# Two-layer graph attention block with layer norms and a residual

A Trainium2 kernel in raw Bass, and a series of changes to it. Each change is traced through the code, then its result is given.

The kernel walks batch elements in pairs; each pair has four slots, layer 0 for both elements and then layer 1 for both, and `run_slots` unrolls the first and last slots around a loop. Five engines each run their own program: the sync engine loads and stores, TensorE does projections, scores, context and transposes, and ScalarE, VectorE and GpSimd evacuate, mask, normalise and finish. Each matmul operand is split into a rounded `hi` part and a `lo` remainder, and three passes accumulate their products in PSUM. Most buffers are single or doubled by element parity, so reuse is guarded by explicit semaphore waits and each engine's program order. Most awaited values come from `Slot.done` and its variants, which turn a slot's position into a running total of increments.

## The inputs

The reference program's inputs, by name, type and shape:

~~~text
x: float32 [32, 256, 384]
adj: float32 [32, 256, 256]
L0_gnn_W_left: float32 [2, 384, 384]
L0_gnn_W_right: float32 [2, 384, 384]
L0_gnn_W_lin: float32 [2, 384, 384]
L0_gnn_b_lin: float32 [2, 384]
L0_gnn_ln_a: float32 [2, 384]
L0_gnn_ln_b: float32 [2, 384]
~~~

## The kernel

This version passes the check below.

~~~python
from contextlib import ExitStack
import concourse.bass as bass
from concourse import mybir
F32 = mybir.dt.float32
F32R = mybir.dt.float32r
ALU = mybir.AluOpType
ACT = mybir.ActivationFunctionType
P = 128
PAIR = 2
PHASES = 4
LN_EPS = 1e-3
SUM_EPS = 1e-10
OUT_EPS = 1e-5
PASSES = (("hi", "hi"), ("lo", "hi"), ("hi", "lo"))
class Slot:
    def __init__(self, pair, phase):
        self.pair, self.phase = pair, phase
        self.parity = phase % PAIR
        self.layer = phase // PAIR
        self.batch = pair * PAIR + self.parity
    @staticmethod
    def count(n):
        if isinstance(n, int):
            return max(n, 0)
        assert n.min_val > 0
        return n
    def shift(self, d):
        return Slot(self.pair + (self.phase + d) // PHASES, (self.phase + d) % PHASES)
    def done(self, per_slot, k):
        n = self.pair * (PHASES * per_slot) + (self.phase * per_slot + k)
        return self.count(n)
    def done_batch(self, per_batch, k):
        n = self.pair * (PAIR * per_batch) + (self.parity * per_batch + k)
        return self.count(n)
    def done_own(self, per, k):
        n = self.pair * per + k
        return self.count(n)
def build(nc, x, adj, w_left, w_right, w_lin, b_lin, ln_a, ln_b, out):
    B, S, H = x.shape
    L = w_left.shape[0]
    NS, NH = S // P, H // P
    assert S == 2 * P and H == 3 * P and L == 2 and B % PAIR == 0
    PAIRS = B // PAIR
    TEMPER = float(H) ** 0.5
    SCORES = 3 * P
    HL = H + 2
    WARM_UP = 28
    TILE = 32
    QUARTERS = P // TILE
    DDOF = (H / (H - 1.0)) ** 0.5
    with ExitStack() as ctx:
        def sb(name, shape, dt=F32):
            return ctx.enter_context(nc.sbuf_tensor(name, shape, dt))
        def bank(name, shape):
            return ctx.enter_context(nc.psum_tensor(name, shape, F32))
        def sem(name):
            return ctx.enter_context(nc.semaphore(name))
        def parts(name, shape):
            return {"hi": sb(name + "_hi", shape, F32R), "lo": sb(name + "_lo", shape, F32R)}
        wr = parts("wr", [P, L, NH, H])
        wl = parts("wl", [P, L, NH, H])
        wt = parts("wt", [P, L, NH, H])
        w_stage = sb("w_stage", [P, 3, NH, H])
        b_row = sb("b_row", [P, L, H])
        a_row = sb("a_row", [P, H])
        c_row = sb("c_row", [P, H])
        a_col = sb("a_col", [P, NH])
        c_col = sb("c_col", [P, NH])
        ident = sb("ident", [P, P])
        later = sb("later", [P, NS, P])
        not_later = sb("not_later", [P, NS, P])
        warm = sb("warm", [P, 1])
        half = sb("half", [P, NS])
        neg_half = sb("neg_half", [P, NS])
        x_tiles = sb("x_tiles", [P, PAIR, NH, S])
        x_t = sb("x_t", [P, PAIR, NH, S])
        x_res = sb("x_res", [P, PAIR, NS, H])
        adj_stage = sb("adj_stage", [P, PAIR, NS, S])
        adj_tiles = sb("adj_tiles", [P, PAIR, NS, S])
        mask = sb("mask", [P, PAIR, NS, SCORES])
        adj_t = sb("adj_t", [P, PAIR, NS, S])
        ht = parts("ht", [P, PAIR, NH, S])
        hl = parts("hl", [P, PAIR, NS, HL])
        y = sb("y", [P, PAIR, NS, H])
        h_full = sb("h_full", [P, NH, S])
        g = parts("g", [P, NH, 2 * S])
        hl_full = sb("hl_full", [P, NS, H])
        masked = sb("masked", [P, NS, SCORES])
        expd = sb("expd", [P, NS, S])
        p_full = sb("p_full", [P, NS, S])
        pt = parts("pt", [P, NS, S])
        z = sb("z", [P, NS, H])
        stats = sb("stats", [P, NS, 6])
        moments = sb("moments", [P, NS, 2])
        sum_eps = sb("sum_eps", [P, NS])
        std = sb("std", [P, NS])
        denom = sb("denom", [P, NS])
        inv_std = sb("inv_std", [P, NS])
        shift = sb("shift", [P, NS])
        out_stats = sb("out_stats", [P, NS, 6])
        out_moments = sb("out_moments", [P, NS, 2])
        out_var = sb("out_var", [P, PAIR, NS])
        out_inv = sb("out_inv", [P, PAIR, NS])
        out_mean = sb("out_mean", [P, PAIR, NS])
        out_shift = sb("out_shift", [P, PAIR, NS])
        proj = [bank(f"proj{c}", [P, 2 * S]) for c in range(NH)]
        score = [bank(f"score{j}", [P, 2 * S]) for j in range(NS)]
        ctx_ps = bank("ctx_ps", [P, NS, 2 * S])
        tr = bank("tr", [P, 2 * S])
        tr_bank = [tr[:, 0:S], ctx_ps[:, 0, 0:S], ctx_ps[:, 1, 0:S]]
        lin_bank = [[score[1][:, 0:H], ctx_ps[:, 0, 0:H], ctx_ps[:, 1, 0:H]], [proj[c][:, 0:H] for c in range(NH)]]
        w_loaded = [[sem(f"w{l}{n}_loaded") for n in ("right", "left", "lin")] for l in range(L)]
        bias_loaded = sem("bias_loaded")
        rows_loaded = sem("rows_loaded")
        x_loaded = [sem(f"x_loaded{p}") for p in range(PAIR)]
        adj_loaded = [sem(f"adj_loaded{p}") for p in range(PAIR)]
        adj_tiles_loaded = [sem(f"adj_tiles_loaded{p}") for p in range(PAIR)]
        x_res_loaded = [sem(f"x_res_loaded{p}") for p in range(PAIR)]
        stored = [sem(f"stored{p}") for p in range(PAIR)]
        stored_half = sem("stored_half")
        last_y = sem("last_y")
        last_half_ready = sem("last_half_ready")
        consts_ready = sem("consts_ready")
        ident_filled = sem("ident_filled")
        ones_ready = sem("ones_ready")
        wt_done = sem("wt_done")
        wt_hi_ready = sem("wt_hi_ready")
        wt_lo_ready = sem("wt_lo_ready")
        w_hi_ready = sem("w_hi_ready")
        w_lo_ready = sem("w_lo_ready")
        ht_hi_ready = sem("ht_hi_ready")
        ht_lo_ready = sem("ht_lo_ready")
        g_done = sem("g_done")
        g_hi_ready = sem("g_hi_ready")
        g_lo_ready = sem("g_lo_ready")
        hl_done = sem("hl_done")
        hl_full_ready = sem("hl_full_ready")
        hl_hi_ready = sem("hl_hi_ready")
        hl_lo_ready = sem("hl_lo_ready")
        score_done = sem("score_done")
        masked_ready = sem("masked_ready")
        summed_ready = sem("summed_ready")
        exp_ready = sem("exp_ready")
        p_full_ready = sem("p_full_ready")
        p_hi_ready = sem("p_hi_ready")
        p_lo_ready = sem("p_lo_ready")
        ctx_done = sem("ctx_done")
        stats_ready = sem("stats_ready")
        sum_ready = sem("sum_ready")
        moments_ready = sem("moments_ready")
        std_ready = sem("std_ready")
        denom_ready = sem("denom_ready")
        inv_ready = sem("inv_ready")
        shift_ready = sem("shift_ready")
        normed_ready = sem("normed_ready")
        x_t_ready = sem("x_t_ready")
        adj_t_ready = sem("adj_t_ready")
        mask_ready = sem("mask_ready")
        transposed = sem("transposed")
        h_full_ready = sem("h_full_ready")
        weighted_ready = sem("weighted_ready")
        scaled_ready = sem("scaled_ready")
        rectified_ready = sem("rectified_ready")
        resid_ready = sem("resid_ready")
        out_stats_ready = sem("out_stats_ready")
        out_moments_ready = sem("out_moments_ready")
        out_var_ready = sem("out_var_ready")
        out_inv_ready = sem("out_inv_ready")
        out_shift_ready = sem("out_shift_ready")
        out_ready = sem("out_ready")
        def element(dram, b):
            size = dram.shape[1] * dram.shape[2]
            flat = dram.rearrange("b s h -> (b s h)")[bass.ds(b * size, size)]
            return flat.rearrange("(n p h) -> p n h", p=P, h=dram.shape[2])
        def tiles(dram, b, to, quarter):
            size = dram.shape[1] * dram.shape[2]
            flat = dram.rearrange("b s h -> (b s h)")[bass.ds(b * size, size)]
            rows = flat.rearrange("(t r k q c) -> q r k t c", r=TILE, q=QUARTERS, c=TILE, k=dram.shape[2] // P)
            return (to[quarter * TILE:(quarter + 1) * TILE].rearrange("r k (t c) -> r k t c", c=TILE),
                    rows[quarter])
        def ahead(eng, dram, b, *counts):
            for value in (b * (dram.shape[1] * dram.shape[2] * 4), *counts):
                if not isinstance(value, int):
                    eng.to_reg(value)
        block = ctx.enter_context(nc.Block())
        def run_slots(eng, slot, first, last):
            first()
            for phase in (0, 1):
                slot(Slot(0, phase), at_start=(phase == 0), at_end=False)
            with eng.Fori(0, PAIRS - 1) as pair:
                for phase in (2, 3):
                    slot(Slot(pair, phase), at_start=False, at_end=False)
                for phase in (0, 1):
                    slot(Slot(pair + 1, phase), at_start=False, at_end=False)
            for phase in (2, 3):
                slot(Slot(PAIRS - 1, phase), at_start=False, at_end=(phase == 3))
            last()
        LAST = Slot(PAIRS - 1, PHASES - 1)
        @block.sync
        def _(sp):
            def load_x(b, p, quarters=range(QUARTERS)):
                for quarter in quarters:
                    sp.dma_start(*tiles(x, b, x_tiles[:, p], quarter)).then_inc(x_loaded[p], 16)
            def load_adj(b, p):
                for quarter in range(QUARTERS):
                    sp.dma_start(*tiles(adj, b, adj_tiles[:, p], quarter)).then_inc(adj_tiles_loaded[p], 16)
                sp.dma_start(adj_stage[:, p], element(adj, b)).then_inc(adj_loaded[p], 16)
            def load_w(l, n, w):
                sp.dma_start(w_stage[:, n], w[l].rearrange("(k p) h -> p k h", p=P)).then_inc(w_loaded[l][n], 16)
            def first():
                load_x(0, 0, range(NS))
                load_w(0, 0, w_right)
                load_w(0, 2, w_lin)
                load_adj(0, 0)
                load_x(1, 1)
                for l in range(L):
                    sp.dma_start(b_row[:, l, :], b_lin[l].partition_broadcast(P)).then_inc(bias_loaded, 16)
                sp.wait_ge(wt_done, NH)
                load_w(1, 2, w_lin)
                for n, w in enumerate((w_right, w_left)):
                    sp.wait_ge(w_lo_ready, (n + 1) * NH)
                    load_w(1, n, w)
                load_adj(1, 1)
                sp.dma_start(a_col[:, :], ln_a[0].rearrange("(k p) -> p k", p=P),
                             allow_slow_non_contiguous=True).then_inc(rows_loaded, 16)
                sp.dma_start(c_col[:, :], ln_b[0].rearrange("(k p) -> p k", p=P),
                             allow_slow_non_contiguous=True).then_inc(rows_loaded, 16)
                sp.dma_start(a_row[:, :], ln_a[1].partition_broadcast(P)).then_inc(rows_loaded, 16)
                sp.dma_start(c_row[:, :], ln_b[1].partition_broadcast(P)).then_inc(rows_loaded, 16)
            def store(s):
                ahead(sp, out, s.batch, s.done_batch(NS, NS))
                sp.wait_ge(out_ready, s.done_batch(NS, NS))
                sp.dma_start(element(out, s.batch), y[:, s.parity]).then_inc(stored[s.parity], 16)
            def load_residual(s):
                ahead(sp, x, s.batch, s.done_own(16, 0))
                sp.wait_ge(stored[s.parity], s.done_own(16, 0))
                sp.dma_start(x_res[:, s.parity], element(x, s.batch)).then_inc(x_res_loaded[s.parity], 16)
            def load_next(s):
                ahead(sp, x, s.batch + PAIR, s.done_batch(1, 1))
                ahead(sp, adj, s.batch + PAIR)
                sp.wait_ge(x_t_ready, s.done_batch(1, 1))
                sp.wait_ge(mask_ready, s.done_batch(1, 1))
                load_x(s.batch + PAIR, s.parity)
                load_adj(s.batch + PAIR, s.parity)
            first()
            for phase in (0, 1):
                load_next(Slot(0, phase))
                load_residual(Slot(0, phase))
            with sp.Fori(0, PAIRS - 2) as pair:
                for phase in (0, 1):
                    load_next(Slot(pair + 1, phase))
                    store(Slot(pair, phase))
                    load_residual(Slot(pair + 1, phase))
            for phase in (0, 1):
                store(Slot(PAIRS - 2, phase))
                load_residual(Slot(PAIRS - 1, phase))
            store(LAST.shift(-1))
            sp.wait_ge(last_half_ready, 1)
            sp.dma_start(out[LAST.batch, P:S], y[:, LAST.parity, 1]).then_inc(stored_half, 16)
            sp.wait_ge(stored[0], 16 * PAIRS)
            sp.wait_ge(stored[1], 16 * (PAIRS - 1))
            sp.wait_ge(stored_half, 2 * 16)
        @block.tensor
        def _(pe):
            def transpose_lin(l, blocks):
                pe.wait_ge(w_loaded[l][2], 16)
                for k in blocks:
                    if l == 0:
                        pass
                    elif k < NS:
                        pe.wait_ge(hl_full_ready, k + 1)
                    else:
                        pe.wait_ge(g_lo_ready, k + 1)
                    for o in range(NH):
                        last = nc.tensor.transpose(lin_bank[l][k][:, o * P:(o + 1) * P],
                                                   w_stage[:, 2, o, k * P:(k + 1) * P], ident[:, :])
                    last.then_inc(wt_done, 1)
            def transpose_z(s):
                pe.wait_ge(normed_ready, s.shift(-2).done(NS, NS))
                pe.wait_ge(h_full_ready, s.done_batch(NH, 1 - NH))
                for k in range(NH):
                    for i in range(NS):
                        last = nc.tensor.transpose(tr_bank[k][:, i * P:(i + 1) * P],
                                                   z[:, i, k * P:(k + 1) * P], ident[:, :])
                    last.then_inc(transposed, 1)
            def project(s, c):
                if c < NS:
                    pe.wait_ge(hl_full_ready, s.done(NS, c + 1 - NS))
                if s.phase == 1 and isinstance(s.pair, int):
                    pe.wait_ge(wt_lo_ready, NH + c + 1)
                for w, at in ((wr, 0), (wl, S)):
                    for k in range(NH):
                        for n, (a, b) in enumerate(PASSES):
                            if c == 0 and at == 0 and n == 0:
                                pe.wait_ge(ht_hi_ready, s.done(NH, k + 1))
                            if c == 0 and n < 2:
                                part_ready = w_hi_ready if a == "hi" else w_lo_ready
                                pe.wait_ge(part_ready, (2 * s.layer + at // S) * NH + k + 1)
                            if c == 0 and at == 0 and n == 2:
                                pe.wait_ge(ht_lo_ready, s.done(NH, k + 1))
                            last = nc.tensor.matmul(proj[c][:, at:at + S],
                                                    w[a][:, s.layer, k, c * P:(c + 1) * P],
                                                    ht[b][:, s.parity, k, :],
                                                    start=(k == 0 and n == 0), stop=(k == NH - 1 and n == 2))
                last.then_inc(g_done, 1)
            def linear(s, i):
                pe.wait_ge(g_lo_ready, s.done(NH, i + 1))
                for k in range(NH):
                    if i == 0:
                        pe.wait_ge(wt_lo_ready, NH * s.layer + k + 1)
                    for n, (a, b) in enumerate(PASSES):
                        last = nc.tensor.matmul(proj[i][:, 0:H], ht[a][:, s.parity, k, i * P:(i + 1) * P],
                                                wt[b][:, s.layer, k, :],
                                                start=(k == 0 and n == 0), stop=(k == NH - 1 and n == 2))
                last.then_inc(hl_done, 1)
            def scores(s, j):
                if j == 0:
                    pe.wait_ge(g_lo_ready, s.done(NH, NH))
                pe.wait_ge(masked_ready, s.done(NS, j + 1 - NS))
                for k in range(NH):
                    for n, (a, b) in enumerate(PASSES):
                        last = nc.tensor.matmul(score[j][:, 0:SCORES], ht[a][:, s.parity, k, j * P:(j + 1) * P],
                                                g[b][:, k, j * P:j * P + SCORES],
                                                start=(k == 0 and n == 0), stop=(k == NH - 1 and n == 2))
                last.then_inc(score_done, 1)
            def context(s):
                pe.wait_ge(hl_lo_ready, s.done(NS, NS))
                pe.wait_ge(normed_ready, s.done(NS, 0))
                nxt = s.shift(1)
                if s is not LAST and nxt.layer == 1:
                    pe.wait_ge(h_full_ready, nxt.done_batch(NH, NH))
                for j in range(NS):
                    pe.wait_ge(p_lo_ready, s.done(NS, j + 1))
                    for i in range(NS):
                        q = i if j == 0 else 1 - i
                        for n, (a, b) in enumerate(PASSES):
                            wide = HL if b == "hi" else H
                            last = nc.tensor.matmul(ctx_ps[:, i, 0:wide], pt[a][:, j, q * P:(q + 1) * P],
                                                    hl[b][:, s.parity, j, 0:wide],
                                                    start=(j == 0 and n == 0), stop=(j == NS - 1 and n == 2))
                        if j == NS - 1:
                            last.then_inc(ctx_done, 1)
            def slot(s, at_start, at_end):
                prev, nxt = s.shift(-1), s.shift(1)
                project(s, 0)
                project(s, 1)
                if at_start:
                    transpose_lin(0, range(NH))
                if not at_start:
                    context(prev)
                project(s, 2)
                linear(s, 0)
                if not at_end and nxt.layer == 1:
                    transpose_z(nxt)
                linear(s, 1)
                if at_start:
                    transpose_lin(1, (0,))
                scores(s, 0)
                if at_start:
                    transpose_lin(1, (1, 2))
                scores(s, 1)
            def first():
                pe.wait_ge(consts_ready, 1)
                for _ in range(WARM_UP):
                    nc.tensor.transpose(tr[:, 0:P], ident[:, :], ident[:, :])
                pe.wait_ge(ones_ready, PAIR * NS)
            def last():
                context(LAST)
            run_slots(pe, slot, first, last)
        @block.scalar
        def _(act):
            def take_w(l, n):
                w = (wr, wl)[n]
                act.wait_ge(w_loaded[l][n], 16)
                for k in range(NH):
                    nc.scalar.copy(w["hi"][:, l, k], w_stage[:, n, k]).then_inc(w_hi_ready, 1)
            def take_lin(l, blocks):
                for k in blocks:
                    act.wait_ge(wt_done, NH * l + k + 1)
                    nc.scalar.copy(wt["hi"][:, l, k, :], lin_bank[l][k]).then_inc(wt_hi_ready, 1)
            def take_h(s):
                act.wait_ge(score_done, s.done(NS, -NS))
                for k in range(NH):
                    if s.layer == 0:
                        act.wait_ge(x_t_ready, s.done_batch(1, 1))
                        nc.scalar.copy(ht["hi"][:, s.parity, k, :], x_t[:, s.parity, k, :]).then_inc(ht_hi_ready, 1)
                    else:
                        act.wait_ge(transposed, s.done_batch(NH, k + 1))
                        nc.scalar.activation(ht["hi"][:, s.parity, k, :], tr_bank[k], ACT.Relu,
                                             bias=c_col[:, k:k + 1],
                                             scale=a_col[:, k:k + 1]).then_inc(ht_hi_ready, 1)
                        act.wait_ge(ht_lo_ready, s.done(NH, k + 1 - NH))
                        nc.scalar.activation(h_full[:, k, :], tr_bank[k], ACT.Relu, bias=c_col[:, k:k + 1],
                                             scale=a_col[:, k:k + 1]).then_inc(h_full_ready, 1)
            def take_g(s, c):
                act.wait_ge(g_done, s.done(NH, c + 1))
                act.wait_ge(score_done, s.done(NS, 0))
                nc.scalar.copy(g["hi"][:, c, :], proj[c][:, :]).then_inc(g_hi_ready, 1)
            def take_hl(s, i):
                act.wait_ge(hl_full_ready, s.done(NS, i + 1))
                act.wait_ge(ctx_done, s.done(NS, -NS))
                nc.scalar.copy(hl["hi"][:, s.parity, i, 0:H], hl_full[:, i, :]).then_inc(hl_hi_ready, 1)
            def exponent(s, j):
                act.wait_ge(summed_ready, s.done(NS, j + 1))
                act.wait_ge(p_full_ready, s.done(NS, j + 1 - NS))
                nc.scalar.activation(expd[:, j, :], masked[:, j, 0:S], ACT.Exp,
                                     scale=1.0 / TEMPER).then_inc(exp_ready, 1)
            def normalise(s):
                if s.layer == 0:
                    act.wait_ge(transposed, s.done_batch(NH, 0))
                else:
                    act.wait_ge(x_res_loaded[s.parity], s.done_own(16, 16))
                for i in range(NS):
                    act.wait_ge(shift_ready, s.done(NS, i + 1))
                    nc.scalar.activation(z[:, i, :] if s.layer == 0 else y[:, s.parity, i, :], ctx_ps[:, i, 0:H],
                                         ACT.Identity, bias=shift[:, i:i + 1],
                                         scale=inv_std[:, i:i + 1]).then_inc(normed_ready, 1)
            def rectify(s):
                for i in range(NS):
                    yi = y[:, s.parity, i, :]
                    act.wait_ge(scaled_ready, s.done_batch(NS, i + 1))
                    nc.scalar.activation(yi, yi, ACT.Relu).then_inc(rectified_ready, 1)
            def finish_block(s, i):
                nc.scalar.activation(y[:, s.parity, i, :], y[:, s.parity, i, :], ACT.Identity,
                                     bias=out_shift[:, s.parity, i:i + 1],
                                     scale=out_inv[:, s.parity, i:i + 1]).then_inc(out_ready, 1)
            def finish(s):
                act.wait_ge(out_shift_ready, s.done_batch(1, 1))
                for i in range(NS):
                    finish_block(s, i)
            def slot(s, at_start, at_end):
                prev, before, nxt = s.shift(-1), s.shift(-2), s.shift(1)
                output_before = before.layer == 1 and not (isinstance(s.pair, int) and s.pair == 0)
                if not at_start:
                    exponent(prev, 1)
                take_g(s, 0)
                if output_before:
                    rectify(before)
                if at_start:
                    take_lin(0, range(NH))
                take_g(s, 1)
                if isinstance(s.pair, int) and s.pair == 0 and s.phase == 1:
                    take_w(1, 1)
                    act.wait_ge(rows_loaded, 4 * 16)
                if output_before and s.phase == 1:
                    finish(before.shift(-1))
                if not at_start and prev.layer == 0:
                    normalise(prev)
                take_g(s, 2)
                if not at_start and prev.layer == 1:
                    normalise(prev)
                if not at_end:
                    take_h(nxt)
                take_hl(s, 0)
                take_hl(s, 1)
                if at_start:
                    take_lin(1, (0,))
                exponent(s, 0)
                if output_before and s.phase == 1:
                    finish(before)
                if at_start:
                    take_lin(1, (1, 2))
                    take_w(1, 0)
            def first():
                for quarter in range(NS, QUARTERS):
                    act.dma_start(*tiles(x, 0, x_tiles[:, 0], quarter)).then_inc(x_loaded[0], 16)
                act.dma_start(w_stage[:, 1], w_left[0].rearrange("(k p) h -> p k h", p=P)).then_inc(w_loaded[0][1], 16)
                act.wait_ge(consts_ready, 1)
                nc.scalar.copy(warm[:, :], ident[:, 0:1])
                take_h(Slot(0, 0))
                for n in range(2):
                    take_w(0, n)
            def last():
                exponent(LAST, 1)
                rectify(LAST.shift(-1))
                finish(LAST.shift(-1))
                act.wait_ge(out_shift_ready, LAST.done_batch(1, 1))
                finish_block(LAST, 0)
                act.wait_ge(out_ready, LAST.done_batch(NS, 1))
                act.dma_start(out[LAST.batch, 0:P], y[:, LAST.parity, 0]).then_inc(stored_half, 16)
            run_slots(act, slot, first, last)
        @block.vector
        def _(dve):
            def split_w(l, n):
                w = (wr, wl)[n]
                for k in range(NH):
                    dve.wait_ge(w_hi_ready, (2 * l + n) * NH + k + 1)
                    if l == 1:
                        dve.wait_ge(w_lo_ready, 3 * NH)
                    nc.vector.tensor_tensor(w["lo"][:, l, k], w_stage[:, n, k], w["hi"][:, l, k].bitcast(F32),
                                            ALU.subtract).then_inc(w_lo_ready, 1)
            def split_lin(l, blocks):
                for k in blocks:
                    dve.wait_ge(wt_hi_ready, NH * l + k + 1)
                    nc.vector.tensor_tensor(wt["lo"][:, l, k, :], lin_bank[l][k], wt["hi"][:, l, k, :].bitcast(F32),
                                            ALU.subtract).then_inc(wt_lo_ready, 1)
            def transpose_x(s):
                dve.wait_ge(x_loaded[s.parity], s.done_own(16 * QUARTERS, 16 * QUARTERS))
                nc.vector.transpose(x_t[:, s.parity].rearrange("p k s -> p (k s)"),
                                    x_tiles[:, s.parity].rearrange("p k s -> p (k s)")).then_inc(x_t_ready, 1)
            def transpose_adj(s):
                dve.wait_ge(adj_tiles_loaded[s.parity], s.done_own(16 * QUARTERS, 16 * QUARTERS))
                for j in range(NS):
                    for n in range(NS):
                        i = n if j == 0 else 1 - n
                        nc.vector.transpose(adj_t[:, s.parity, j, n * P:(n + 1) * P],
                                            adj_tiles[:, s.parity, j, i * P:(i + 1) * P]).then_inc(adj_t_ready, 1)
            def split_h(s):
                for k in range(NH):
                    hi, lo = (ht[a][:, s.parity, k, :] for a in ("hi", "lo"))
                    if s.layer == 1:
                        dve.wait_ge(h_full_ready, s.done_batch(NH, k + 1))
                    dve.wait_ge(ht_hi_ready, s.done(NH, k + 1))
                    nc.vector.tensor_tensor(lo, h_full[:, k, :] if s.layer else x_t[:, s.parity, k, :], hi.bitcast(F32),
                                            ALU.subtract).then_inc(ht_lo_ready, 1)
            def split_g(s, c):
                dve.wait_ge(g_hi_ready, s.done(NH, c + 1))
                nc.vector.tensor_tensor(g["lo"][:, c, :], proj[c][:, :], g["hi"][:, c, :].bitcast(F32),
                                        ALU.subtract).then_inc(g_lo_ready, 1)
            def add_bias(s, i):
                dve.wait_ge(hl_done, s.done(NS, i + 1))
                dve.wait_ge(hl_lo_ready, s.done(NS, i + 1 - NS))
                nc.vector.tensor_tensor(hl_full[:, i, :], proj[i][:, 0:H], b_row[:, s.layer, :],
                                        ALU.add).then_inc(hl_full_ready, 1)
            def mask_scores(s, j):
                dve.wait_ge(score_done, s.done(NS, j + 1))
                dve.wait_ge(mask_ready, s.done_batch(1, 1))
                dve.wait_ge(exp_ready, s.done(NS, j + 1 - NS))
                nc.vector.tensor_tensor(masked[:, j, :], score[j][:, 0:SCORES], mask[:, s.parity, j, :],
                                        ALU.mult).then_inc(masked_ready, 1)
                dve.wait_ge(masked_ready, s.done(NS, j + 1))
                nc.vector.tensor_tensor(masked[:, j, 0:P], masked[:, j, 0:P], masked[:, j, 2 * P:3 * P],
                                        ALU.add).then_inc(summed_ready, 1)
            def weigh(s, j):
                dve.wait_ge(exp_ready, s.done(NS, j + 1))
                nc.vector.tensor_tensor(p_full[:, j, :], expd[:, j, :], adj_t[:, s.parity, j, :],
                                        ALU.mult).then_inc(p_full_ready, 1)
            def take_p(s, j):
                dve.wait_ge(p_full_ready, s.done(NS, j + 1))
                dve.wait_ge(ctx_done, s.done(NS, 0))
                nc.vector.tensor_copy(pt["hi"][:, j, :], p_full[:, j, :]).then_inc(p_hi_ready, 1)
            def split_p(s, j):
                dve.wait_ge(p_hi_ready, s.done(NS, j + 1))
                nc.vector.tensor_tensor(pt["lo"][:, j, :], p_full[:, j, :], pt["hi"][:, j, :].bitcast(F32),
                                        ALU.subtract).then_inc(p_lo_ready, 1)
            def norm_scalars(s):
                for i in range(NS):
                    dve.wait_ge(ctx_done, s.done(NS, i + 1))
                    nc.vector.bn_stats(stats[:, i, :], ctx_ps[:, i, 0:H]).then_inc(stats_ready, 1)
                    dve.wait_ge(stats_ready, s.done(NS, i + 1))
                    nc.vector.tensor_scalar(sum_eps[:, i:i + 1], ctx_ps[:, i, H:H + 1], LN_EPS, LN_EPS * SUM_EPS,
                                            ALU.mult, ALU.add).then_inc(sum_ready, 1)
                    nc.vector.bn_aggr(moments[:, i, :], stats[:, i, :]).then_inc(moments_ready, 1)
                if s is LAST:
                    centre(s)
                for i in range(NS):
                    dve.wait_ge(sum_ready, s.done(NS, i + 1))
                    dve.wait_ge(std_ready, s.done(NS, i + 1))
                    nc.vector.scalar_tensor_tensor(denom[:, i:i + 1], std[:, i:i + 1], DDOF, sum_eps[:, i:i + 1],
                                                   ALU.mult, ALU.add).then_inc(denom_ready, 1)
                    dve.wait_ge(denom_ready, s.done(NS, i + 1))
                    nc.vector.reciprocal(inv_std[:, i:i + 1], denom[:, i:i + 1]).then_inc(inv_ready, 1)
                    if s is not LAST:
                        dve.wait_ge(inv_ready, s.done(NS, i + 1))
                        nc.vector.scalar_tensor_tensor(shift[:, i:i + 1], moments[:, i, 0:1], -1.0,
                                                       inv_std[:, i:i + 1], ALU.mult,
                                                       ALU.mult).then_inc(shift_ready, 1)
            def centre(s):
                dve.wait_ge(moments_ready, s.done(NS, NS))
                dve.wait_ge(x_res_loaded[s.parity], s.done_own(16, 16))
                for i in range(NS):
                    nc.vector.scalar_tensor_tensor(y[:, s.parity, i, :], ctx_ps[:, i, 0:H], moments[:, i, 0:1],
                                                   a_row[:, :], ALU.subtract, ALU.mult).then_inc(last_y, 1)
            def scale(s):
                for i in range(NS):
                    yi = y[:, s.parity, i, :]
                    dve.wait_ge(inv_ready, s.done(NS, i + 1))
                    dve.wait_ge(last_y, i + 1)
                    nc.vector.scalar_tensor_tensor(yi, yi, inv_std[:, i:i + 1], c_row[:, :], ALU.mult,
                                                   ALU.add).then_inc(last_y, 1)
            def add_residual(s):
                for i in range(NS):
                    yi = y[:, s.parity, i, :]
                    dve.wait_ge(last_y, NS + i + 1)
                    nc.vector.scalar_tensor_tensor(yi, yi, 0.0, x_res[:, s.parity, i, :], ALU.max,
                                                   ALU.add).then_inc(resid_ready, 1)
            def measure(s, i):
                dve.wait_ge(resid_ready, s.done_batch(NS, i + 1))
                nc.vector.bn_stats(out_stats[:, i, :], y[:, s.parity, i, :]).then_inc(out_stats_ready, 1)
            def out_variance(s):
                for i in range(NS):
                    nc.vector.bn_aggr(out_moments[:, i, :], out_stats[:, i, :]).then_inc(out_moments_ready, 1)
                dve.wait_ge(out_moments_ready, s.done_batch(NS, NS))
                nc.vector.tensor_scalar(out_var[:, s.parity, :], out_moments[:, :, 1], OUT_EPS, None,
                                        ALU.add).then_inc(out_var_ready, 1)
                nc.vector.tensor_copy(out_mean[:, s.parity, :], out_moments[:, :, 0]).then_inc(out_var_ready, 1)
            def out_scalars(s):
                dve.wait_ge(out_inv_ready, s.done_batch(1, 1))
                nc.vector.scalar_tensor_tensor(out_shift[:, s.parity, :], out_mean[:, s.parity, :], -1.0,
                                               out_inv[:, s.parity, :], ALU.mult,
                                               ALU.mult).then_inc(out_shift_ready, 1)
            def slot(s, at_start, at_end):
                prev, before, nxt = s.shift(-1), s.shift(-2), s.shift(1)
                output_before = before.layer == 1 and not (isinstance(s.pair, int) and s.pair == 0)
                if not at_start:
                    mask_scores(prev, 1)
                    weigh(prev, 0)
                    take_p(prev, 0)
                    weigh(prev, 1)
                    split_p(prev, 0)
                    take_p(prev, 1)
                    split_p(prev, 1)
                split_g(s, 0)
                if at_start:
                    split_lin(0, range(NH))
                if s.layer == 0:
                    transpose_adj(s)
                split_g(s, 1)
                if output_before and s.phase == 1:
                    out_scalars(before.shift(-1))
                if not at_start:
                    norm_scalars(prev)
                if isinstance(s.pair, int) and s.pair == 0 and s.phase == 1:
                    split_w(1, 1)
                if at_start:
                    transpose_x(nxt)
                split_g(s, 2)
                more = s.phase == PAIR and not (isinstance(s.pair, int) and s.pair == PAIRS - 1)
                if more:
                    transpose_x(s.shift(2))
                if at_start:
                    dve.wait_ge(bias_loaded, L * 16)
                add_bias(s, 0)
                if output_before:
                    for i in range(NS):
                        measure(before, i)
                if more:
                    transpose_x(s.shift(3))
                if output_before:
                    dve.wait_ge(out_stats_ready, before.done_batch(NS, NS))
                add_bias(s, 1)
                if not at_end:
                    split_h(nxt)
                if output_before and s.phase == 1:
                    out_variance(before)
                if at_start:
                    split_lin(1, (0,))
                mask_scores(s, 0)
                if output_before and s.phase == 0:
                    out_variance(before)
                if output_before and s.phase == 1:
                    out_scalars(before)
                if at_start:
                    split_lin(1, (1, 2))
            def first():
                ones = [hl["hi"][:, p, i, H:HL].bitcast(F32) for p in range(PAIR) for i in range(NS)]
                for t in ones:
                    nc.vector.memset(t, 1.0).then_inc(ones_ready, 1)
                transpose_x(Slot(0, 0))
                split_h(Slot(0, 0))
                for n in range(2):
                    split_w(0, n)
            def last():
                before = LAST.shift(-1)
                dve.wait_ge(rows_loaded, 4 * 16)
                mask_scores(LAST, 1)
                weigh(LAST, 0)
                take_p(LAST, 0)
                weigh(LAST, 1)
                split_p(LAST, 0)
                take_p(LAST, 1)
                split_p(LAST, 1)
                for i in range(NS):
                    measure(before, i)
                dve.wait_ge(out_stats_ready, before.done_batch(NS, NS))
                out_variance(before)
                norm_scalars(LAST)
                out_scalars(before)
                scale(LAST)
                add_residual(LAST)
                for i in range(NS):
                    measure(LAST, i)
                dve.wait_ge(out_stats_ready, LAST.done_batch(NS, NS))
                out_variance(LAST)
                out_scalars(LAST)
                dve.wait_ge(out_shift_ready, LAST.done_batch(1, 1))
                yi = y[:, LAST.parity, 1, :]
                nc.vector.tensor_scalar(yi, yi, out_inv[:, LAST.parity, 1:2], out_shift[:, LAST.parity, 1:2],
                                        ALU.mult, ALU.add).then_inc(last_half_ready, 1)
            run_slots(dve, slot, first, last)
        @block.gpsimd
        def _(pool):
            def deviation(s):
                for i in range(NS):
                    pool.wait_ge(moments_ready, s.done(NS, i + 1))
                    pool.wait_ge(denom_ready, s.done(NS, i + 1 - NS))
                    nc.gpsimd.tensor_tensor(std[:, i:i + 1], moments[:, i, 1:2], half[:, i:i + 1],
                                            ALU.pow).then_inc(std_ready, 1)
            def out_deviation(s):
                pool.wait_ge(out_var_ready, s.done_batch(2, 2))
                nc.gpsimd.tensor_tensor(out_inv[:, s.parity, :], out_var[:, s.parity, :], neg_half[:, :],
                                        ALU.pow).then_inc(out_inv_ready, 1)
            def add_residual(s, i):
                yi = y[:, s.parity, i, :]
                pool.wait_ge(rectified_ready, s.done_batch(NS, i + 1))
                nc.gpsimd.tensor_tensor(yi, yi, x_res[:, s.parity, i, :], ALU.add).then_inc(resid_ready, 1)
            def split_hl(s, i):
                pool.wait_ge(hl_hi_ready, s.done(NS, i + 1))
                nc.gpsimd.tensor_tensor(hl["lo"][:, s.parity, i, 0:H], hl_full[:, i, :],
                                        hl["hi"][:, s.parity, i, 0:H].bitcast(F32),
                                        ALU.subtract).then_inc(hl_lo_ready, 1)
            def make_mask(s):
                m, a, at = mask[:, s.parity], adj_stage[:, s.parity], adj_t[:, s.parity]
                pool.wait_ge(adj_t_ready, s.done_batch(4, 4))
                pool.wait_ge(adj_loaded[s.parity], s.done_own(16, 16))
                pool.wait_ge(masked_ready, s.done(NS, -NS))
                diagonal = a.rearrange("p n (m q) -> p (n m) q", q=P)[:, 0::NS + 1, :]
                nc.gpsimd.tensor_tensor(m[:, :, 0:P], diagonal, later[:, :, :], ALU.mult)
                nc.gpsimd.tensor_tensor(m[:, :, 2 * P:3 * P], at[:, :, 0:P], not_later[:, :, :], ALU.mult)
                nc.gpsimd.tensor_copy(m[:, 0, P:2 * P], a[:, 0, P:2 * P])
                nc.gpsimd.tensor_copy(m[:, 1, P:2 * P], at[:, 1, P:2 * P]).then_inc(mask_ready, 1)
            def scale(s, i):
                yi = y[:, s.parity, i, :]
                pool.wait_ge(rows_loaded, 4 * 16)
                pool.wait_ge(normed_ready, s.done(NS, i + 1))
                nc.gpsimd.tensor_tensor(yi, yi, a_row[:, :], ALU.mult).then_inc(weighted_ready, 1)
                pool.wait_ge(weighted_ready, s.done_batch(NS, i + 1))
                nc.gpsimd.tensor_tensor(yi, yi, c_row[:, :], ALU.add).then_inc(scaled_ready, 1)
            def slot(s, at_start, at_end):
                prev, before = s.shift(-1), s.shift(-2)
                output = not at_start and prev.layer == 1
                output_before = before.layer == 1 and not (isinstance(s.pair, int) and s.pair == 0)
                if output_before:
                    for i in range(NS):
                        add_residual(before, i)
                if not at_start:
                    deviation(prev)
                if s.layer == 0:
                    make_mask(s)
                for i in range(NS):
                    if i == 1 and output_before and s.phase == 1:
                        out_deviation(before)
                    split_hl(s, i)
                    if output:
                        scale(prev, i)
                if output_before and s.phase == 0:
                    out_deviation(before)
                if at_start:
                    for k in range(NH):
                        pool.wait_ge(w_hi_ready, 2 * NH + k + 1)
                        nc.gpsimd.tensor_tensor(wr["lo"][:, 1, k], w_stage[:, 0, k], wr["hi"][:, 1, k].bitcast(F32),
                                                ALU.subtract).then_inc(w_lo_ready, 1)
            def first():
                nc.gpsimd.memset(ident[:, :], 1.0).then_inc(ident_filled, 1)
                pool.wait_ge(ident_filled, 1)
                nc.gpsimd.affine_select(out=ident[:, :], in_=ident[:, :], pattern=[[-1, P]], compare_op=ALU.is_equal,
                                        fill=0.0, base=0, channel_multiplier=1).then_inc(consts_ready, 1)
                nc.gpsimd.memset(half[:, :], 0.5)
                nc.gpsimd.memset(neg_half[:, :], -0.5)
                nc.gpsimd.memset(later[:, :, :], 1.0).then_inc(ident_filled, 1)
                nc.gpsimd.memset(not_later[:, :, :], 1.0).then_inc(ident_filled, 1)
                pool.wait_ge(ident_filled, 3)
                for j in range(NS):
                    nc.gpsimd.affine_select(out=later[:, j, :], in_=later[:, j, :], pattern=[[1, P]],
                                            compare_op=ALU.is_gt, fill=0.0, base=0,
                                            channel_multiplier=-1).then_inc(consts_ready, 1)
                    nc.gpsimd.affine_select(out=not_later[:, j, :], in_=not_later[:, j, :], pattern=[[-1, P]],
                                            compare_op=ALU.is_ge, fill=0.0, base=0,
                                            channel_multiplier=1).then_inc(consts_ready, 1)
                pool.wait_ge(consts_ready, 1 + 2 * NS)
            def last():
                for i in range(NS):
                    add_residual(LAST.shift(-1), i)
                out_deviation(LAST.shift(-1))
                deviation(LAST)
                out_deviation(LAST)
            run_slots(pool, slot, first, last)
_INS = ["x", "adj", "L0_gnn_W_left", "L0_gnn_W_right", "L0_gnn_W_lin", "L0_gnn_b_lin", "L0_gnn_ln_a", "L0_gnn_ln_b"]
def kernel(**inputs):
    import numpy as _np
    import concourse.bacc as _bacc
    from concourse import mybir as _mybir
    from concourse.bass_utils import run_bass_kernel_spmd as _run
    nc = _bacc.Bacc("TRN2", target_bir_lowering=False, num_devices=1)
    arrays, args = {}, []
    for name in _INS:
        a = _np.ascontiguousarray(inputs[name])
        arrays[f"in_{name}"] = a
        args.append(nc.dram_tensor(f"in_{name}", a.shape, _mybir.dt.from_np(a.dtype), kind="ExternalInput").ap())
    out = nc.dram_tensor("out_0", inputs["x"].shape, _mybir.dt.float32, kind="ExternalOutput").ap()
    build(nc, *args, out)
    r = _run(nc, [arrays], core_ids=[0])
    return r.results[0]["out_0"]
~~~

## The check

Each version is built for the chip and then run in the instruction-level simulator with its race detector on. The run must end, and the outputs must be finite and agree with the reference within bounds. A version can fail by a data race (a PSUM bank conflict among them), a semaphore race, a deadlock, NaN or inf, wrong values, a read of memory that it has not written, or a refusal by the build. The simulator fills memory that was never written with NaN and refuses most reads of bytes that still belong to an earlier tile.

## Change 1, to the kernel above

~~~diff
--- before.py
+++ after.py
@@ -44,7 +44,6 @@
     TEMPER = float(H) ** 0.5
     SCORES = 3 * P
     HL = H + 2
-    WARM_UP = 28
     TILE = 32
     QUARTERS = P // TILE
     DDOF = (H / (H - 1.0)) ** 0.5
@@ -361,8 +360,6 @@
                 scores(s, 1)
             def first():
                 pe.wait_ge(consts_ready, 1)
-                for _ in range(WARM_UP):
-                    nc.tensor.transpose(tr[:, 0:P], ident[:, :], ident[:, :])
                 pe.wait_ge(ones_ready, PAIR * NS)
             def last():
                 context(LAST)
@@ -386,10 +383,6 @@
                         nc.scalar.copy(ht["hi"][:, s.parity, k, :], x_t[:, s.parity, k, :]).then_inc(ht_hi_ready, 1)
                     else:
                         act.wait_ge(transposed, s.done_batch(NH, k + 1))
-                        nc.scalar.activation(ht["hi"][:, s.parity, k, :], tr_bank[k], ACT.Relu,
-                                             bias=c_col[:, k:k + 1],
-                                             scale=a_col[:, k:k + 1]).then_inc(ht_hi_ready, 1)
-                        act.wait_ge(ht_lo_ready, s.done(NH, k + 1 - NH))
                         nc.scalar.activation(h_full[:, k, :], tr_bank[k], ACT.Relu, bias=c_col[:, k:k + 1],
                                              scale=a_col[:, k:k + 1]).then_inc(h_full_ready, 1)
             def take_g(s, c):
@@ -439,9 +432,6 @@
                 if at_start:
                     take_lin(0, range(NH))
                 take_g(s, 1)
-                if isinstance(s.pair, int) and s.pair == 0 and s.phase == 1:
-                    take_w(1, 1)
-                    act.wait_ge(rows_loaded, 4 * 16)
                 if output_before and s.phase == 1:
                     finish(before.shift(-1))
                 if not at_start and prev.layer == 0:
@@ -449,9 +439,13 @@
                 take_g(s, 2)
                 if not at_start and prev.layer == 1:
                     normalise(prev)
+                if at_start:
+                    take_w(1, 0)
+                take_hl(s, 0)
                 if not at_end:
                     take_h(nxt)
-                take_hl(s, 0)
+                if at_start:
+                    take_w(1, 1)
                 take_hl(s, 1)
                 if at_start:
                     take_lin(1, (0,))
@@ -460,7 +454,7 @@
                     finish(before)
                 if at_start:
                     take_lin(1, (1, 2))
-                    take_w(1, 0)
+                    act.wait_ge(rows_loaded, 4 * 16)
             def first():
                 for quarter in range(NS, QUARTERS):
                     act.dma_start(*tiles(x, 0, x_tiles[:, 0], quarter)).then_inc(x_loaded[0], 16)
@@ -481,14 +475,6 @@
             run_slots(act, slot, first, last)
         @block.vector
         def _(dve):
-            def split_w(l, n):
-                w = (wr, wl)[n]
-                for k in range(NH):
-                    dve.wait_ge(w_hi_ready, (2 * l + n) * NH + k + 1)
-                    if l == 1:
-                        dve.wait_ge(w_lo_ready, 3 * NH)
-                    nc.vector.tensor_tensor(w["lo"][:, l, k], w_stage[:, n, k], w["hi"][:, l, k].bitcast(F32),
-                                            ALU.subtract).then_inc(w_lo_ready, 1)
             def split_lin(l, blocks):
                 for k in blocks:
                     dve.wait_ge(wt_hi_ready, NH * l + k + 1)
@@ -510,6 +496,7 @@
                     hi, lo = (ht[a][:, s.parity, k, :] for a in ("hi", "lo"))
                     if s.layer == 1:
                         dve.wait_ge(h_full_ready, s.done_batch(NH, k + 1))
+                        nc.vector.tensor_copy(hi, h_full[:, k, :]).then_inc(ht_hi_ready, 1)
                     dve.wait_ge(ht_hi_ready, s.done(NH, k + 1))
                     nc.vector.tensor_tensor(lo, h_full[:, k, :] if s.layer else x_t[:, s.parity, k, :], hi.bitcast(F32),
                                             ALU.subtract).then_inc(ht_lo_ready, 1)
@@ -620,8 +607,6 @@
                     out_scalars(before.shift(-1))
                 if not at_start:
                     norm_scalars(prev)
-                if isinstance(s.pair, int) and s.pair == 0 and s.phase == 1:
-                    split_w(1, 1)
                 if at_start:
                     transpose_x(nxt)
                 split_g(s, 2)
@@ -636,11 +621,11 @@
                         measure(before, i)
                 if more:
                     transpose_x(s.shift(3))
+                if not at_end:
+                    split_h(nxt)
                 if output_before:
                     dve.wait_ge(out_stats_ready, before.done_batch(NS, NS))
                 add_bias(s, 1)
-                if not at_end:
-                    split_h(nxt)
                 if output_before and s.phase == 1:
                     out_variance(before)
                 if at_start:
@@ -658,8 +643,11 @@
                     nc.vector.memset(t, 1.0).then_inc(ones_ready, 1)
                 transpose_x(Slot(0, 0))
                 split_h(Slot(0, 0))
-                for n in range(2):
-                    split_w(0, n)
+                for n, w in enumerate((wr, wl)):
+                    for k in range(NH):
+                        dve.wait_ge(w_hi_ready, n * NH + k + 1)
+                        nc.vector.tensor_tensor(w["lo"][:, 0, k], w_stage[:, n, k], w["hi"][:, 0, k].bitcast(F32),
+                                                ALU.subtract).then_inc(w_lo_ready, 1)
             def last():
                 before = LAST.shift(-1)
                 dve.wait_ge(rows_loaded, 4 * 16)
@@ -746,10 +734,12 @@
                 if output_before and s.phase == 0:
                     out_deviation(before)
                 if at_start:
-                    for k in range(NH):
-                        pool.wait_ge(w_hi_ready, 2 * NH + k + 1)
-                        nc.gpsimd.tensor_tensor(wr["lo"][:, 1, k], w_stage[:, 0, k], wr["hi"][:, 1, k].bitcast(F32),
-                                                ALU.subtract).then_inc(w_lo_ready, 1)
+                    for n, w in enumerate((wr, wl)):
+                        for k in range(NH):
+                            pool.wait_ge(w_hi_ready, (2 + n) * NH + k + 1)
+                            nc.gpsimd.tensor_tensor(w["lo"][:, 1, k], w_stage[:, n, k],
+                                                    w["hi"][:, 1, k].bitcast(F32),
+                                                    ALU.subtract).then_inc(w_lo_ready, 1)
             def first():
                 nc.gpsimd.memset(ident[:, :], 1.0).then_inc(ident_filled, 1)
                 pool.wait_ge(ident_filled, 1)
~~~

The change removes the TensorE warm-up, has `split_h` copy layer-1 `ht["hi"]` from `h_full` instead of ScalarE writing it, moves layer-1 left-weight splitting to GpSimd, and reorders `take_w`, `take_hl`, `take_h` and `split_h`. Two things are to be checked: whether every `h_full` block is rewritten only after `split_h` has read it, and whether `split_h(nxt)` before `add_bias(s, 1)` leaves no circular wait.

ScalarE's `take_h` writes `h_full[:, k, :]` after `act.wait_ge(transposed, s.done_batch(NH, k + 1))`. VectorE's `split_h` reads the block in `nc.vector.tensor_copy(hi, h_full[:, k, :])` and, once that copy is counted in `ht_hi_ready`, in the subtract that raises `ht_lo_ready`. On TensorE, `project(s, 0)` of a layer-1 slot waits for `ht_lo_ready` up to `s.done(NH, NH)`, all three subtracts, and the next `transpose_z` stands behind it. The `transposed` count that releases a rewrite therefore follows every read.

In VectorE's slot `add_bias(s, 0)` precedes `split_h(nxt)`. ScalarE reaches `take_h(nxt)` behind `take_hl(s, 0)`, which needs `hl_full_ready` at `s.done(NS, 1)`, given by `add_bias(s, 0)`. For layer 1, `transpose_z(nxt)` stands between `linear(s, 0)` and `linear(s, 1)`, and its `normed_ready` comes from `normalise(prev)`, ahead of `take_g(s, 2)`. For layer 0, `x_t_ready` comes from a `transpose_x` ahead of `split_h(nxt)`. In slot 0 `take_w(1, 0)` also stands ahead of `take_hl(s, 0)`, and its load waits for `wt_done` 3, raised on TensorE ahead of `linear(s, 0)`, and `w_lo_ready` 3, raised in VectorE's `first`. None of these needs `add_bias(s, 1)`, so the waits form no circle.

Verdict: it passes the check.

Result: the version passed the check.

## Change 2, on top of change 1

~~~diff
--- before.py
+++ after.py
@@ -446,6 +446,7 @@
                     take_h(nxt)
                 if at_start:
                     take_w(1, 1)
+                take_hl(s, 0)
                 take_hl(s, 1)
                 if at_start:
                     take_lin(1, (0,))
@@ -459,7 +460,7 @@
                 for quarter in range(NS, QUARTERS):
                     act.dma_start(*tiles(x, 0, x_tiles[:, 0], quarter)).then_inc(x_loaded[0], 16)
                 act.dma_start(w_stage[:, 1], w_left[0].rearrange("(k p) h -> p k h", p=P)).then_inc(w_loaded[0][1], 16)
-                act.wait_ge(consts_ready, 1)
+                act.wait_ge(ident_filled, 1)
                 nc.scalar.copy(warm[:, :], ident[:, 0:1])
                 take_h(Slot(0, 0))
                 for n in range(2):
~~~

The change adds a `take_hl(s, 0)` call after `take_w(1, 1)` in ScalarE's `slot`, and makes ScalarE's `first` wait on `ident_filled` rather than `consts_ready` before copying into `warm`. Two things are to be checked: whether `hl_hi_ready` counts and `hl["hi"]` writes stay in step with `split_hl`, and whether the `warm` copy's read of `ident` is ordered against GpSimd's writes to it.

GpSimd's `split_hl` waits for `hl_hi_ready` at `s.done(NS, i + 1)`, which allots two counts to a slot. ScalarE's slot now raises it three times: `take_hl(s, 0)` before `take_h(nxt)`, the added call, and `take_hl(s, 1)`. In slot 0, count 2 comes from the repeated block 0, so `split_hl(s, 1)` is released before `hl["hi"]` block 1 is written. That is a real fault, but ScalarE reaches no `take_hl` until its `first` is behind it.

In `first`, GpSimd fills `ident` by `memset`, which raises `ident_filled` to 1. It waits for that 1 and rewrites `ident` in place by `affine_select`, which raises `consts_ready`. ScalarE's `act.wait_ge(ident_filled, 1)` is met by the `memset` alone. One count thus releases both the read in `nc.scalar.copy(warm[:, :], ident[:, 0:1])` and the in-place write, with no wait between the two. `warm` stands only at its allocation and in this copy, so this fault alone would not harm a chip's output; the race detector still rejects the unordered pair.

Verdict: it fails with a data race.

Result: the version failed with a data race.

~~~text
RaceCondition: Single-core race (core 0)
READ(ident) without proper synchronization with prior op WRITE(ident) which is Pool instruction #7, but this READ is only synchronized with Pool instructions through #5.
Prior Instruction I-2750 :  PL TensorScalarAffineSelect wait:S[ident_filled]>=1 out=[dt.float32@ident_set:[[128, 128], [1, 128]]] in=[R[Pool_zero], dt.float32@ident_set:[[128, 128], [1, 128]]] base=0 pattern=[[-1, 128]] channel_multiplier=1 compare_op=AluOpType.is_equal fill_value=nan  update:S[consts_ready]++1
Current Instruction I-1496 : ACT TensorCopy wait:S[ident_filled]>=1 out=[dt.float32@warm_set:[[1, 128], [1, 1]]] in=[dt.float32@ident_set:[[128, 128], [1, 1]]] 
~~~

## Change 3, on top of change 1

~~~diff
--- before.py
+++ after.py
@@ -226,6 +226,11 @@
                              allow_slow_non_contiguous=True).then_inc(rows_loaded, 16)
                 sp.dma_start(a_row[:, :], ln_a[1].partition_broadcast(P)).then_inc(rows_loaded, 16)
                 sp.dma_start(c_row[:, :], ln_b[1].partition_broadcast(P)).then_inc(rows_loaded, 16)
+                for n, w in enumerate((w_right, w_left)):
+                    sp.wait_ge(w_lo_ready, (n + 1) * NH)
+                    load_w(1, n, w)
+                sp.wait_ge(wt_done, NH)
+                load_w(1, 2, w_lin)
             def store(s):
                 ahead(sp, out, s.batch, s.done_batch(NS, NS))
                 sp.wait_ge(out_ready, s.done_batch(NS, NS))
@@ -441,11 +446,11 @@
                     normalise(prev)
                 if at_start:
                     take_w(1, 0)
-                take_hl(s, 0)
                 if not at_end:
                     take_h(nxt)
                 if at_start:
                     take_w(1, 1)
+                take_hl(s, 0)
                 take_hl(s, 1)
                 if at_start:
                     take_lin(1, (0,))
@@ -496,7 +501,6 @@
                     hi, lo = (ht[a][:, s.parity, k, :] for a in ("hi", "lo"))
                     if s.layer == 1:
                         dve.wait_ge(h_full_ready, s.done_batch(NH, k + 1))
-                        nc.vector.tensor_copy(hi, h_full[:, k, :]).then_inc(ht_hi_ready, 1)
                     dve.wait_ge(ht_hi_ready, s.done(NH, k + 1))
                     nc.vector.tensor_tensor(lo, h_full[:, k, :] if s.layer else x_t[:, s.parity, k, :], hi.bitcast(F32),
                                             ALU.subtract).then_inc(ht_lo_ready, 1)
@@ -621,11 +625,11 @@
                         measure(before, i)
                 if more:
                     transpose_x(s.shift(3))
-                if not at_end:
-                    split_h(nxt)
                 if output_before:
                     dve.wait_ge(out_stats_ready, before.done_batch(NS, NS))
                 add_bias(s, 1)
+                if not at_end:
+                    split_h(nxt)
                 if output_before and s.phase == 1:
                     out_variance(before)
                 if at_start:
~~~

The change appends a further set of layer-1 weight loads to the sync engine's `first`, moves `take_hl(s, 0)` after `take_h` and `split_h` after `add_bias(s, 1)`, and removes the `tensor_copy` from `split_h`. Two things are to be checked: whether the added loads write `w_stage` only when no engine is reading it, and whether layer-1 `ht["hi"]` is written and `ht_hi_ready` reaches every awaited count.

The appended loop waits for `w_lo_ready` at 3 and 6, the thresholds that the loop earlier in `first` has already passed. Those counts are VectorE's layer-0 subtracts, so they clear `w_stage` of layer-0 readers only. After the first layer-1 load, ScalarE's `take_w(1, 0)` reads `w_stage[:, 0, k]` in slot 0, counted as `w_hi_ready` 7 to 9. The appended `load_w(1, 0, w_right)` writes the same bytes behind a wait for 3, which says nothing of those reads: a data race on `w_stage`. The values repeat, yet both loads raise `w_loaded[1][0]`, and the Trainium skill's page "DMA: Bandwidth & Descriptors" states that a second transfer's early completions can fill the first's count.

Layer-1 `ht["hi"]` has also lost its writer, since `take_h` there writes only `h_full`. In slot 1, `split_h(nxt)` waits for `ht_hi_ready` at 7 while two layer-0 slots give 6. That stall is met later: slot 0's reads and the sync engine's `first` need nothing from it.

Verdict: it fails with a data race.

Result: the version failed with a data race.

~~~text
RaceCondition: Single-core race (core 0)
WRITE(w_stage) without proper synchronization with prior op READ(w_stage) which is Activation instruction #20, but this WRITE is only synchronized with Activation instructions through #13. The current op is SDMA packets on HWDGE queue of SP (qSPDynamicHW) engines 0,1,2,3,4,5,6,7,8,9,10,11,12,13,14,15 (#27 on engine 0).
Prior Instruction I-1534 : ACT TensorCopy wait:S[w1right_loaded]>=16 out=[dt.float32r@wr_hi_set+1152:[[2304, 128], [1, 384]]] in=[dt.float32@w_stage_set:[[3456, 128], [1, 384]]]  update:S[w_hi_ready]++1
[cut]
~~~

## Change 4, on top of change 1

~~~diff
--- before.py
+++ after.py
@@ -68,7 +68,6 @@
         ident = sb("ident", [P, P])
         later = sb("later", [P, NS, P])
         not_later = sb("not_later", [P, NS, P])
-        warm = sb("warm", [P, 1])
         half = sb("half", [P, NS])
         neg_half = sb("neg_half", [P, NS])
         x_tiles = sb("x_tiles", [P, PAIR, NH, S])
@@ -109,7 +108,6 @@
         tr_bank = [tr[:, 0:S], ctx_ps[:, 0, 0:S], ctx_ps[:, 1, 0:S]]
         lin_bank = [[score[1][:, 0:H], ctx_ps[:, 0, 0:H], ctx_ps[:, 1, 0:H]], [proj[c][:, 0:H] for c in range(NH)]]
         w_loaded = [[sem(f"w{l}{n}_loaded") for n in ("right", "left", "lin")] for l in range(L)]
-        bias_loaded = sem("bias_loaded")
         rows_loaded = sem("rows_loaded")
         x_loaded = [sem(f"x_loaded{p}") for p in range(PAIR)]
         adj_loaded = [sem(f"adj_loaded{p}") for p in range(PAIR)]
@@ -208,17 +206,17 @@
                 sp.dma_start(w_stage[:, n], w[l].rearrange("(k p) h -> p k h", p=P)).then_inc(w_loaded[l][n], 16)
             def first():
                 load_x(0, 0, range(NS))
-                load_w(0, 0, w_right)
+                load_w(0, 1, w_left)
                 load_w(0, 2, w_lin)
                 load_adj(0, 0)
                 load_x(1, 1)
-                for l in range(L):
-                    sp.dma_start(b_row[:, l, :], b_lin[l].partition_broadcast(P)).then_inc(bias_loaded, 16)
-                sp.wait_ge(wt_done, NH)
-                load_w(1, 2, w_lin)
                 for n, w in enumerate((w_right, w_left)):
                     sp.wait_ge(w_lo_ready, (n + 1) * NH)
                     load_w(1, n, w)
+                for l in range(L):
+                    sp.dma_start(b_row[:, l, :], b_lin[l].partition_broadcast(P)).then_inc(rows_loaded, 16)
+                sp.wait_ge(wt_done, NH)
+                load_w(1, 2, w_lin)
                 load_adj(1, 1)
                 sp.dma_start(a_col[:, :], ln_a[0].rearrange("(k p) -> p k", p=P),
                              allow_slow_non_contiguous=True).then_inc(rows_loaded, 16)
@@ -454,13 +452,11 @@
                     finish(before)
                 if at_start:
                     take_lin(1, (1, 2))
-                    act.wait_ge(rows_loaded, 4 * 16)
+                    act.wait_ge(rows_loaded, 6 * 16)
             def first():
+                act.dma_start(w_stage[:, 0], w_right[0].rearrange("(k p) h -> p k h", p=P)).then_inc(w_loaded[0][0], 16)
                 for quarter in range(NS, QUARTERS):
                     act.dma_start(*tiles(x, 0, x_tiles[:, 0], quarter)).then_inc(x_loaded[0], 16)
-                act.dma_start(w_stage[:, 1], w_left[0].rearrange("(k p) h -> p k h", p=P)).then_inc(w_loaded[0][1], 16)
-                act.wait_ge(consts_ready, 1)
-                nc.scalar.copy(warm[:, :], ident[:, 0:1])
                 take_h(Slot(0, 0))
                 for n in range(2):
                     take_w(0, n)
@@ -614,7 +610,7 @@
                 if more:
                     transpose_x(s.shift(2))
                 if at_start:
-                    dve.wait_ge(bias_loaded, L * 16)
+                    dve.wait_ge(rows_loaded, 6 * 16)
                 add_bias(s, 0)
                 if output_before:
                     for i in range(NS):
@@ -650,7 +646,6 @@
                                                 ALU.subtract).then_inc(w_lo_ready, 1)
             def last():
                 before = LAST.shift(-1)
-                dve.wait_ge(rows_loaded, 4 * 16)
                 mask_scores(LAST, 1)
                 weigh(LAST, 0)
                 take_p(LAST, 0)
@@ -709,7 +704,6 @@
                 nc.gpsimd.tensor_copy(m[:, 1, P:2 * P], at[:, 1, P:2 * P]).then_inc(mask_ready, 1)
             def scale(s, i):
                 yi = y[:, s.parity, i, :]
-                pool.wait_ge(rows_loaded, 4 * 16)
                 pool.wait_ge(normed_ready, s.done(NS, i + 1))
                 nc.gpsimd.tensor_tensor(yi, yi, a_row[:, :], ALU.mult).then_inc(weighted_ready, 1)
                 pool.wait_ge(weighted_ready, s.done_batch(NS, i + 1))
~~~

The change drops `warm`, swaps which queues load the layer-0 left and right weights, reorders sync-engine loads, folds `bias_loaded` into `rows_loaded`, and removes later `rows_loaded` waits. Two things are to be checked: whether `rows_loaded` can reach `6 * 16` without needing work behind VectorE's wait for it, and whether GpSimd's `scale` reads `a_row` and `c_row` only after they have landed.

Six loads raise `rows_loaded`: two of `b_row`, then `a_col`, `c_col`, `a_row` and `c_row`, so `6 * 16` means that all have landed. Ahead of the last, the sync engine waits for `w_lo_ready` at 3 and 6 and `wt_done` at 3. The six subtracts stand in VectorE's `first`, and their `w_hi_ready` comes from ScalarE's `take_w(0, n)`, whose loads have no wait in front. `wt_done` comes from `transpose_lin(0, range(NH))`, behind `project(s, 0)` and `project(s, 1)`, which use `ht` and layer-0 weights made in `first`. VectorE's wait stands after `split_g(s, 2)` in slot 0, so nothing behind it is needed.

GpSimd's `scale` runs for layer-1 slots. For slot 2 it waits for `normed_ready` at `s.done(NS, 1)` = 5, and slots 0 and 1 give only 4. Count 5 is ScalarE's `normalise` of slot 2, issued in slot 3, after `act.wait_ge(rows_loaded, 6 * 16)` at the end of slot 0. `a_row` and `c_row` have landed before that. VectorE's `last` reads them behind its own slot-0 wait.

Verdict: it passes the check.

Result: the version passed the check.

## Change 5, on top of change 1

~~~diff
--- before.py
+++ after.py
@@ -383,6 +383,10 @@
                         nc.scalar.copy(ht["hi"][:, s.parity, k, :], x_t[:, s.parity, k, :]).then_inc(ht_hi_ready, 1)
                     else:
                         act.wait_ge(transposed, s.done_batch(NH, k + 1))
+                        nc.scalar.activation(ht["hi"][:, s.parity, k, :], tr_bank[k], ACT.Relu,
+                                             bias=c_col[:, k:k + 1],
+                                             scale=a_col[:, k:k + 1]).then_inc(ht_hi_ready, 1)
+                        act.wait_ge(ht_lo_ready, s.done(NH, k + 1 - NH))
                         nc.scalar.activation(h_full[:, k, :], tr_bank[k], ACT.Relu, bias=c_col[:, k:k + 1],
                                              scale=a_col[:, k:k + 1]).then_inc(h_full_ready, 1)
             def take_g(s, c):
@@ -441,11 +445,11 @@
                     normalise(prev)
                 if at_start:
                     take_w(1, 0)
-                take_hl(s, 0)
                 if not at_end:
                     take_h(nxt)
                 if at_start:
                     take_w(1, 1)
+                take_hl(s, 0)
                 take_hl(s, 1)
                 if at_start:
                     take_lin(1, (0,))
@@ -496,7 +500,6 @@
                     hi, lo = (ht[a][:, s.parity, k, :] for a in ("hi", "lo"))
                     if s.layer == 1:
                         dve.wait_ge(h_full_ready, s.done_batch(NH, k + 1))
-                        nc.vector.tensor_copy(hi, h_full[:, k, :]).then_inc(ht_hi_ready, 1)
                     dve.wait_ge(ht_hi_ready, s.done(NH, k + 1))
                     nc.vector.tensor_tensor(lo, h_full[:, k, :] if s.layer else x_t[:, s.parity, k, :], hi.bitcast(F32),
                                             ALU.subtract).then_inc(ht_lo_ready, 1)
@@ -621,11 +624,11 @@
                         measure(before, i)
                 if more:
                     transpose_x(s.shift(3))
-                if not at_end:
-                    split_h(nxt)
                 if output_before:
                     dve.wait_ge(out_stats_ready, before.done_batch(NS, NS))
                 add_bias(s, 1)
+                if not at_end:
+                    split_h(nxt)
                 if output_before and s.phase == 1:
                     out_variance(before)
                 if at_start:
~~~

The change returns the layer-1 `ht["hi"]` write and the `ht_lo_ready` wait to ScalarE's `take_h`, removes the `split_h` copy, and moves `take_hl(s, 0)` after `take_w(1, 1)` and `split_h` after `add_bias(s, 1)`. Two things are to be checked: whether `ht_hi_ready` rises exactly once per block in slot order, and whether ScalarE's waits ahead of `take_hl(s, 0)` can all be met.

`take_h` alone raises `ht_hi_ready`, once per block in either layer, three per slot. ScalarE calls it in `first` and then as `take_h(nxt)` in each slot but the last. Block k of slot t gives count 3t + k + 1, the `s.done(NH, k + 1)` that `project` and `split_h` await, so the count rises once per block and in slot order.

Let s be slot t. In `take_h(nxt)`, `score_done` at 2t covers scores through slot t-1, issued ahead of `project(s, 0)`. For layer 0, `x_t_ready` comes from an earlier `transpose_x`. For layer 1, `transposed` comes from `transpose_z(nxt)`, behind `linear(s, 0)` and `normalise(prev)`, and `ht_lo_ready` at `nxt.done(NH, k + 1 - NH)` = 3t + k + 1 names slot t's blocks, already awaited by `project(s, 0)`. At the start, `take_w(1, 1)` needs `wt_done` 3 from `transpose_lin(0, range(NH))` and `w_lo_ready` 6 from VectorE's `first`. `take_hl(s, 0)` itself needs `add_bias(s, 0)`, which stands ahead of `split_h(nxt)` and needs `linear(s, 0)` and slot t-1's `hl_lo_ready`. Each of these waits is met by earlier work.

Verdict: it passes the check.

Result: the version passed the check.
